# A change to a kernel

A Trainium2 kernel in Tile for eight cores. Each change is traced through the code before it is run; then its result is given, and at the end why.

## The inputs

From the reference program:

~~~python
kernel_name = 'mk_macaron_d1_jaxref_r8_ecfd3b'
~~~

The reference program's inputs, by name, type and shape, before any split over the cores:

~~~text
L0_attn_x: bfloat16 [8, 256, 128]
L0_attn_Wq: bfloat16 [512, 128]
L0_attn_Wk: bfloat16 [512, 128]
L0_attn_Wv: bfloat16 [1024, 128]
L0_attn_Wg: bfloat16 [1024, 128]
L0_attn_Wo: bfloat16 [128, 1024]
L0_attn_gn_weight: bfloat16 [1024]
L0_attn_gn_bias: bfloat16 [1024]
L0_ffn_ln1_g: bfloat16 [128]
L0_ffn_ln1_b: bfloat16 [128]
L0_ffn_w_qkv: bfloat16 [128, 384]
L0_ffn_b_qkv: bfloat16 [384]
L0_ffn_w_o: bfloat16 [128, 128]
L0_ffn_b_o: bfloat16 [128]
L0_ffn_ln2_g: bfloat16 [128]
L0_ffn_ln2_b: bfloat16 [128]
L0_ffn_gate_w: bfloat16 [128, 8]
L0_ffn_gate_b: bfloat16 [8]
L0_ffn_W1: bfloat16 [8, 128, 512]
L0_ffn_b1: bfloat16 [8, 512]
L0_ffn_W2: bfloat16 [8, 512, 128]
L0_ffn_b2: bfloat16 [8, 128]
~~~

## The kernel

This version passes the check below.

~~~python
import numpy as np
import ml_dtypes
import concourse.bass as bass
import concourse.tile as tile
from concourse import mybir
F32 = mybir.dt.float32
BF = mybir.dt.bfloat16
I32 = mybir.dt.int32
AF = mybir.ActivationFunctionType
ALU = mybir.AluOpType
AX = mybir.AxisListType
EPS = 1e-5
LIMIT = 60.0
SC = 8.0 ** -0.5
CF = 0.25
KB = 1.0 / (128.0 * CF)
MESH = ("core_a", "core_b", "hbm")
def input_shard_spec():
    return {"L0_attn_x": (MESH, None, None)}
def _tables():
    p = np.arange(128)
    t = np.arange(256, dtype=np.float64)
    inv = 1.0 / 10000.0 ** ((p % 32) * 2 / 64.0)
    ang = t[None, :] * inv[:, None]
    sgn = np.where(p % 64 < 32, -1.0, 1.0)[:, None]
    tab = np.zeros((128, 4, 2, 2, 256))
    for ot in range(4):
        h = ot * 2 + p // 64
        s = np.log2(1.0 - 2.0 ** (-5.0 - h))
        gq = 2.0 ** (t[None, :] * s[:, None]) / 8.0
        gk = 2.0 ** (-t[None, :] * s[:, None])
        tab[:, ot, 0, 0] = np.cos(ang) * gq
        tab[:, ot, 0, 1] = np.sin(ang) * gq * sgn
        tab[:, ot, 1, 0] = np.cos(ang) * gk
        tab[:, ot, 1, 1] = np.sin(ang) * gk * sgn
    return tab.reshape(128, -1).astype(np.float32).astype(ml_dtypes.bfloat16)
def kernel(tc, ins, outs):
    nc = tc.nc
    out = outs[0]
    I = {k.replace("L0_", ""): v for k, v in ins.items()}
    with tc.sbuf_pool(name="w", bufs=1) as W, tc.sbuf_pool(name="act", bufs=1) as P, \
            tc.sbuf_pool(name="rot", bufs=3) as R2, \
            tc.psum_pool(name="pa", bufs=2) as PA, tc.psum_pool(name="pb", bufs=4) as PB:
        cnt = [0]
        def pa(dt=F32):
            cnt[0] += 1
            return PA.tile([128, 1024], dt, tag="A", name=f"pa{cnt[0]}")
        def pb(dt=F32, n=512):
            cnt[0] += 1
            return PB.tile([128, n], dt, tag="B", name=f"pb{cnt[0]}")
        def sb(shape, dt, name):
            cnt[0] += 1
            return P.tile(shape, dt, name=f"{name}_{cnt[0]}")
        def wt(shape, dt, name):
            return W.tile(shape, dt, name=name)
        body(nc, tc, I, W, R2, pa, pb, sb, wt)
        x3 = body.x3
        every = W.tile([128, 8, 256], BF, name="every")
        with tc.collective(replica_groups=[list(range(8))], shared_outs=[every[:]], sems=1) as cc:
            (recv,) = cc.sems
            cc.remote_dma_broadcast_einops(every[:], x3[:], remote_sem=recv, repeat="R p f -> S p R f")
            cc.wait_inc(recv, 16, acquire=[every[:]])
        ov = out[:, :, :].rearrange("r (p a) d -> p r a d", a=2)
        nc.sync.dma_start(out=ov, in_=every[:].rearrange("p r (a d) -> p r a d", a=2))
def body(nc, tc, I, W, R2, pa, pb, sb, wt):
    V, S, G, T = nc.vector, nc.scalar, nc.gpsimd, nc.tensor
    with tc.manual_schedule():
        S.preload_act_table_set("natural_log_exp_and_others")
        tab_d = nc.inline_tensor(_tables(), name="tab_d")
        x0 = wt([128, 2, 128], BF, "x0")
        nc.sync.dma_start(out=x0[:], in_=I["attn_x"][0].rearrange("(p a) d -> p a d", a=2))
        vb = wt([128, 8], BF, "vb")
        vg = wt([8, 2, 128], BF, "vg")
        def vload(eng, c0, name, n=1):
            eng.dma_start(out=vb[:, c0:c0 + n], in_=I[name].rearrange("(c p) -> p c", p=128),
                          allow_slow_non_contiguous=True)
        vload(nc.sync, 0, "ffn_ln1_g")
        vload(nc.sync, 1, "ffn_ln1_b")
        wqkv = wt([128, 384], BF, "wqkv")
        nc.sync.dma_start(out=wqkv[:], in_=I["ffn_w_qkv"][:, :])
        vload(nc.sync, 2, "ffn_b_qkv", 3)
        w1 = wt([128, 8, 512], BF, "w1")
        w2 = wt([128, 8, 4, 128], BF, "w2")
        def wload(dst, name, e, pat, **kw):
            nc.sync.dma_start(out=dst[:, e], in_=I[name][e].rearrange(pat, **kw))
        vload(nc.sync, 5, "ffn_ln2_g")
        vload(nc.sync, 6, "ffn_ln2_b")
        wo_f = wt([128, 128], BF, "wo_f")
        nc.sync.dma_start(out=wo_f[:], in_=I["ffn_w_o"][:, :])
        woTf = wt([128, 128], BF, "woTf")
        nc.sync.dma_start_transpose(out=woTf[:], in_=I["ffn_w_o"][:, :])
        vload(nc.sync, 7, "ffn_b_o")
        b1b = wt([128, 8, 512], BF, "b1b")
        def b1load(e):
            nc.sync.dma_start(out=b1b[:, e, :].rearrange("p e f -> p (e f)"),
                              in_=I["ffn_b1"][e].rearrange("e f -> (e f)").rearrange("(o n) -> o n", o=1)
                              .to_broadcast([128, 2048]))
        wload(w1, "ffn_W1", slice(0, 4), "e d f -> d e f")
        b1load(slice(0, 4))
        gw_b = wt([128, 8], BF, "gw_b")
        nc.sync.dma_start(out=gw_b[:], in_=I["ffn_gate_w"][:, :])
        gb_bc = wt([128, 8], BF, "gb_bc")
        nc.sync.dma_start(out=gb_bc[:], in_=I["ffn_gate_b"].rearrange("(o d) -> o d", o=1).to_broadcast([128, 8]))
        b2r = wt([8, 128], BF, "b2r")
        nc.sync.dma_start(out=b2r[:], in_=I["ffn_b2"][:, :])
        wload(w1, "ffn_W1", slice(4, 8), "e d f -> d e f")
        b1load(slice(4, 8))
        wload(w2, "ffn_W2", slice(0, 4), "e (p j) d -> p e j d", j=4)
        wload(w2, "ffn_W2", slice(4, 8), "e (p j) d -> p e j d", j=4)
        nv = wt([128, 8, 128], BF, "nv")
        nc.sync.dma_start(out=nv[:], in_=I["attn_Wv"].rearrange("(a p) i -> p a i", p=128))
        wqT = wt([128, 2, 2, 512], BF, "wqT")
        nc.sync.dma_start_transpose(out=wqT[:, 0, 0, :], in_=I["attn_Wq"][:, :])
        nc.sync.dma_start_transpose(out=wqT[:, 1, 0, :], in_=I["attn_Wk"][:, :])
        wgT = wt([128, 1024], BF, "wgT")
        nc.sync.dma_start_transpose(out=wgT[:], in_=I["attn_Wg"][:, :])
        tab = wt([128, 4, 2, 2, 256], BF, "tab")
        nc.sync.dma_start(out=tab[:].rearrange("p a b c t -> p (a b c t)"), in_=tab_d[:, :])
        woT = wt([128, 8, 128], BF, "woT")
        nc.sync.dma_start_transpose(out=woT[:], in_=I["attn_Wo"][:, :])
        nc.sync.dma_start(out=vg[:, 0, :], in_=I["attn_gn_weight"].rearrange("(a b) -> a b", b=128))
        nc.sync.dma_start(out=vg[:, 1, :], in_=I["attn_gn_bias"].rearrange("(a b) -> a b", b=128))
        ones = wt([128, 128], BF, "ones")
        m16 = wt([128, 16], BF, "m16")
        ident = wt([128, 128], BF, "ident")
        epsc = wt([128, 2], F32, "epsc")
        warm = wt([128, 512], BF, "warm")
        M16 = wt([128, 16, 128], BF, "M16")
        cen = wt([128, 128], BF, "cen")
        identf = wt([128, 128], F32, "identf")
        cmask = wt([128, 128], BF, "cmask")
        sel = wt([128, 8, 128], BF, "sel")
        ebig = wt([128, 8, 128], BF, "ebig")
        v9s = [wt([128, 2, 16, 9], BF, f"v9_{i}") for i in range(2)]
        safes = [wt([128, 2, 128], BF, f"safe{i}") for i in range(2)]
        V.memset(ones[:], 1.0)
        G.affine_select(out=m16[:], in_=ones[:, 0:16], pattern=[[-8, 16]], compare_op=ALU.is_ge, fill=0.0, base=0,
                        channel_multiplier=1)
        G.affine_select(out=m16[:], in_=m16[:], pattern=[[8, 16]], compare_op=ALU.is_ge, fill=0.0, base=7,
                        channel_multiplier=-1)
        G.affine_select(out=ident[:], in_=ones[:], pattern=[[-1, 128]], compare_op=ALU.is_equal, fill=0.0, base=0,
                        channel_multiplier=1)
        V.memset(epsc[:, 0:1], EPS)
        V.memset(epsc[:, 1:2], EPS * EPS)
        V.memset(warm[:], 0.0)
        for i in range(2):
            h8 = slice(8 * i, 8 * i + 8)
            V.tensor_copy(M16[:, h8, :], m16[:, h8].unsqueeze(2).to_broadcast([128, 8, 128]))
        def heat(n):
            wp = pb()
            for _ in range(n):
                T.matmul(wp[:], lhsT=warm[:, 0:128], rhs=warm[:], start=True, stop=True)
        heat(7)
        vc = wt([128, 7], F32, "vc")
        def col(i):
            return vc[:, i:i + 1]
        def early_pool():
            G.memset(v9s[0][:], 1.0)
            G.tensor_copy(identf[:], ident[:])
            G.tensor_scalar_add(cen[:], ident[:], -1.0 / 128)
            G.tensor_copy(vc[:, 5:7], vb[:, 5:7])
            G.tensor_scalar_mul(bkb[:], vb[:, 6:7], KB)
            G.tensor_scalar(LC[:], cen[:], col(5), bkb[:], ALU.mult, ALU.add)
            for i, c in enumerate((4, 6, 7)):
                G.tensor_copy(cb_[:, i, :], vb[:, c:c + 1].to_broadcast([128, 128]))
            G.memset(safes[0][:], 0.0)
        def gate_pool():
            G.tensor_scalar_mul(gwg[:], gw_b[:], col(5))
        def late_pool():
            G.memset(safes[1][:], 0.0)
            G.memset(v9s[1][:], 1.0)
            G.memset(ebig[:], 0.0)
            G.memset(ebig[:].rearrange("p h c -> p (h c)")[:, 0:1024:129], 1.0 / 128)
            G.affine_select(out=sel[:], in_=ones[:].unsqueeze(1).to_broadcast([128, 8, 128]),
                            pattern=[[-1, 8], [0, 128]], compare_op=ALU.is_equal, fill=0.0, base=0,
                            channel_multiplier=1)
            G.affine_select(out=cmask[:], in_=ones[:], pattern=[[1, 128]], compare_op=ALU.is_ge, fill=0.0, base=0,
                            channel_multiplier=-1)
        w1a = wt([128, 8, 512], BF, "w1a")
        LC = wt([128, 128], BF, "LC")
        bkb = wt([128, 1], F32, "bkb")
        gwg = wt([128, 8], F32, "gwg")
        bobs = wt([128, 264], F32, "bobs")
        bobc, bob, gbb = bobs[:, 0:128], bobs[:, 128:256], bobs[:, 256:264]
        woc = wt([128, 128], BF, "woc")
        cb_ = wt([128, 3, 128], BF, "colb")
        def prep_w1(e, eng=None):
            ps = pb()
            T.matmul(ps[:], lhsT=LC[:], rhs=w1[:, e, :], start=True, stop=True)
            V.scalar_tensor_tensor(w1a[:, e, :], b1b[:, e, :], KB, ps[:], ALU.mult, ALU.add)
        def prep_woc():
            ps = pb()
            T.matmul(ps[:, 0:128], lhsT=woTf[:], rhs=cen[:], start=True, stop=True)
            S.copy(woc[:], ps[:, 0:128])
        def prep_small():
            ps = pb()
            T.matmul(ps[:, 0:128], lhsT=cb_[:, 0, :], rhs=woc[:], start=True, stop=False)
            T.matmul(ps[:, 0:128], lhsT=cb_[:, 2, :], rhs=cen[:], start=False, stop=True)
            T.matmul(ps[:, 128:256], lhsT=cb_[:, 0, :], rhs=wo_f[:], start=True, stop=False)
            T.matmul(ps[:, 128:256], lhsT=cb_[:, 2, :], rhs=ident[:], start=False, stop=True)
            T.matmul(ps[:, 256:264], lhsT=cb_[:, 1, :], rhs=gw_b[:], start=True, stop=False)
            T.matmul(ps[:, 256:264], lhsT=ident[:], rhs=gb_bc[:], start=False, stop=True)
            V.tensor_copy(bobs[:], ps[:, 0:264])
        wvT = wt([128, 8, 128], BF, "wvT")
        wow = wt([128, 8, 128], BF, "wow")
        wob = wt([128, 8, 128], BF, "wob")
        gnc = wt([128, 2, 8], F32, "gnc")
        def prep_rot():
            for w in range(2):
                o = wqT[:, w, 0, :].rearrange("p (b s i) -> p b s i", s=2, i=32)
                r = wqT[:, w, 1, :].rearrange("p (b s i) -> p b s i", s=2, i=32)
                for s in range(2):
                    G.tensor_copy(r[:, :, s, :], o[:, :, 1 - s, :])
        def prep_wv(half):
            ps = pb()
            for h in range(4):
                T.matmul(ps[:, 128 * h:128 * h + 128], lhsT=nv[:, 4 * half + h, :], rhs=cen[:], start=True, stop=True)
            V.tensor_copy(wvT[:, 4 * half:4 * half + 4, :].rearrange("p a b -> p (a b)"), ps[:])
        def prep_wo():
            ps = pb(BF, 1024)
            for i in range(2):
                T.transpose(ps[:, 8 * i:8 * i + 8], vg[:, i, :], ident[0:8, 0:8])
            V.tensor_copy(gnc[:].rearrange("p a b -> p (a b)"), ps[:, 0:16])
            for dst, i in ((wow, 0), (wob, 1)):
                G.tensor_tensor(out=dst[:], in0=woT[:], in1=gnc[:, i, :].unsqueeze(2).to_broadcast([128, 8, 128]),
                                op=ALU.mult)
        def stats(xt, mv, a):
            st = sb([128, 6], F32, "st")
            V.bn_stats(out=st[:], in_=xt[:, a, :])
            V.bn_aggr(out=mv[:, a, :], in_=st[:])
        def rstd(dst, src, scale=1.0, bias=None):
            l = sb([128, src.shape[-1]], F32, "l")
            S.activation(l[:], src, AF.Ln, bias=epsc[:, 0:1] if bias is None else bias, scale=scale)
            S.activation(dst, l[:], AF.Exp, scale=-0.5)
        def ffn(xin, n, fills, last):
            fills = dict(fills)
            def fill(k):
                for f in fills.get(k, ()):
                    f()
            q_ = lambda a: slice(128 * a, 128 * a + 128)
            mv = sb([128, 2, 2], F32, "mv")
            r2 = sb([128, 2], F32, "r2")
            r1 = sb([128, 2], F32, "r1")
            h = sb([128, 2, 128], BF, "h")
            hT = sb([128, 256], BF, "hT")
            hp = [pb(BF, 1024) for _ in range(2)]
            qs = sb([128, 256], BF, "qs")
            kT = sb([128, 256], BF, "kT")
            q16 = sb([128, 2, 16, 128], BF, "q16")
            xp = sb([128, 2, 128], F32, "xp")
            v9 = v9s[n]
            if n == 1:
                heat(7)
            for a in range(2):
                stats(xin, mv, a)
                rstd(r2[:, a:a + 1], mv[:, a, 1:2], 1.0 + EPS, epsc[:, 1:2])
            rstd(r1[:], mv[:, :, 1])
            for a in range(2):
                V.tensor_scalar(h[:, a, :], xin[:, a, :], mv[:, a, 0:1], r2[:, a:a + 1], ALU.subtract, ALU.mult)
                T.transpose(hp[a][:, 0:128], h[:, a, :], ident[:])
            if n == 0:
                V.tensor_copy(vc[:, 0:5], vb[:, 0:5])
            def mask_q(a, g, eng=V):
                eng.tensor_tensor(out=q16[:, a, 4 * g:4 * g + 4, :], in0=M16[:, 4 * g:4 * g + 4, :],
                                  in1=qs[:, q_(a)].unsqueeze(1).to_broadcast([128, 4, 128]), op=ALU.mult)
            V.tensor_scalar(hT[:, q_(0)], hp[0][:, 0:128], col(0), col(1), ALU.mult, ALU.add)
            S.activation(hT[:, q_(1)], hp[1][:, 0:128], AF.Identity, bias=col(1), scale=col(0))
            qp = [pb(), pb()]
            kp = pa()
            vp = pa()
            for a in range(2):
                T.matmul(qp[a][:, 0:128], lhsT=wqkv[:, 0:128], rhs=hT[:, q_(a)], start=True, stop=True)
                T.matmul(kp[:, 512 * a:512 * a + 128], lhsT=wqkv[:, 128:256], rhs=hT[:, q_(a)], start=True, stop=True)
            for a in range(2):
                T.matmul(vp[:, 512 * a:512 * a + 128], lhsT=hT[:, q_(a)], rhs=wqkv[:, 256:384], start=True, stop=True)
            for a in range(2):
                V.tensor_scalar(xp[:, a, :], xin[:, a, :], mv[:, a, 0:1], r1[:, a:a + 1], ALU.subtract, ALU.mult)
                if a == 0:
                    V.tensor_scalar_add(qs[:, 0:128], qp[0][:, 0:128], col(2))
                    mask_q(0, 0)
                    mask_q(0, 1)
            S.copy(kT[:, 0:128], kp[:, 0:128])
            S.copy(kT[:, 128:256], kp[:, 512:640])
            S.activation(qs[:, 128:256], qp[1][:, 0:128], AF.Identity, bias=col(2))
            for a in range(2):
                S.copy(v9[:, a, :, 0:8], vp[:, 512 * a:512 * a + 128].rearrange("p (h d) -> p h d", d=8))
            fill(6)
            for g in range(4):
                mask_q(1, g, G)
            PT = sb([128, 2, 2, 16, 128], BF, "PT")
            on = sb([128, 2, 128], BF, "on")
            safe = safes[n]
            fl = sb([128, 1], I32, "fl")
            xpc = sb([128, 2, 128], F32, "xpc")
            bx = sb([128, 2, 128], F32, "bx")
            sps = {}
            def sc(c):
                a, hg, kt = c // 4, (c // 2) % 2, c % 2
                sps[c] = sp = pa()
                for i in range(2):
                    g = 2 * hg + i
                    T.matmul(sp[:, 512 * i:512 * i + 512], lhsT=kT[:, q_(kt)],
                             rhs=q16[:, a, 4 * g:4 * g + 4, :].rearrange("p h q -> p (h q)"), start=True, stop=True)
            def ex(c):
                a, hg, kt = c // 4, (c // 2) % 2, c % 2
                S.activation(PT[:, kt, a, 8 * hg:8 * hg + 8, :].rearrange("p h q -> p (h q)"), sps[c][:], AF.Exp,
                             scale=SC)
            avs = {}
            def av(a, hg):
                if hg == 0:
                    avs[a] = pb()
                v = avs[a][:, 0:144].rearrange("p (h c) -> p h c", c=9)
                for i in range(8 * hg, 8 * hg + 8):
                    for kt in range(2):
                        T.matmul(v[:, i, :], lhsT=PT[:, kt, a, i, :], rhs=v9[:, kt, i, :], start=(kt == 0),
                                 stop=(kt == 1))
                hs = slice(8 * hg, 8 * hg + 8)
                rc = R2.tile([128, 8], F32, name="rcf")
                V.reciprocal(rc[:], v[:, hs, 8])
                V.tensor_tensor(out=on[:, a, 64 * hg:64 * hg + 64].rearrange("p (h c) -> p h c", c=8),
                                in0=v[:, hs, 0:8], in1=rc[:].unsqueeze(2).to_broadcast([128, 8, 8]), op=ALU.mult)
            def select(a, hs):
                V.copy_predicated(on[:, a, hs], fl[:, 0:1].to_broadcast([128, hs.stop - hs.start]), safe[:, a, hs])
            def bound():
                aq = sb([128, 2], F32, "aq")
                V.tensor_reduce(out=aq[:, 0:1], in_=qs[:], axis=AX.X, op=ALU.max, apply_absolute_value=True)
                V.tensor_reduce(out=aq[:, 1:2], in_=kT[:], axis=AX.X, op=ALU.max, apply_absolute_value=True)
                pr = sb([128, 128], BF, "pr")
                V.tensor_scalar(pr[:], ones[:], aq[:, 0:1], aq[:, 1:2], ALU.mult, ALU.mult)
                bp = pb()
                T.matmul(bp[:, 0:16], lhsT=pr[:], rhs=m16[:], start=True, stop=True)
                bm = sb([128, 1], F32, "bm")
                V.tensor_reduce(out=bm[:], in_=bp[:, 0:16], axis=AX.X, op=ALU.max)
                V.tensor_scalar(fl[:], bm[:], LIMIT / SC, None, ALU.is_gt)
            def fallback():
                rv = nc.values_load(fl[0:1, 0:1], min_val=0, max_val=1)
                with tc.If(rv != 0):
                    with tc.For_i(0, 16) as hd:
                        sp = pb()
                        tp = pb(BF, 1024)
                        for a in range(2):
                            T.matmul(sp[:, 0:256], lhsT=q16[:, a, bass.ds(hd, 1), :].rearrange("p h q -> p (h q)"),
                                     rhs=kT[:], start=True, stop=True)
                            nm = R2.tile([128, 1], F32, name="nm")
                            V.tensor_reduce(out=nm[:], in_=sp[:, 0:256], axis=AX.X, op=ALU.max, negate=True)
                            V.tensor_scalar_mul(nm[:], nm[:], SC)
                            pe = R2.tile([128, 256], BF, name="pe")
                            S.activation(pe[:], sp[:, 0:256], AF.Exp, bias=nm[:], scale=SC)
                            for kt in range(2):
                                T.transpose(tp[:, q_(kt)], pe[:, q_(kt)], ident[:])
                            pt = R2.tile([128, 256], BF, name="pts")
                            V.tensor_copy(pt[:], tp[:, 0:256])
                            avp = sp[:, 256:265]
                            for kt in range(2):
                                T.matmul(avp, lhsT=pt[:, q_(kt)],
                                         rhs=v9[:, kt, bass.ds(hd, 1), :].rearrange("p h c -> p (h c)"),
                                         start=(kt == 0), stop=(kt == 1))
                            rc = R2.tile([128, 1], F32, name="rc")
                            V.reciprocal(rc[:], sp[:, 264:265])
                            V.tensor_scalar_mul(safe[:, a, bass.ds(hd * 8, 8)], sp[:, 256:264], rc[:])
            oT = sb([128, 256], BF, "oT")
            yT, hf, hb = {}, {}, {}
            def o_T(a):
                op = pb(BF, 1024)
                T.transpose(op[:, 0:128], on[:, a, :], ident[:])
                V.tensor_copy(oT[:, q_(a)], op[:, 0:128])
            def y_0(a):
                yT[a] = pb()
                T.matmul(yT[a][:, 0:128], lhsT=xpc[:, a, :], rhs=identf[:], start=True, stop=False)
            def y_T(a):
                T.matmul(yT[a][:, 0:128], lhsT=woc[:], rhs=oT[:, q_(a)], start=False, stop=True)
            sy = {}
            def sq(a):
                sy[a] = sb([128, 128], BF, "sqy")
                S.activation(sy[a][:], yT[a][:, 0:128], AF.Square)
            def sumsq(a):
                T.matmul(yT[a][:, 128:256], lhsT=ones[:], rhs=sy[a][:], start=True, stop=True)
            rb = {}
            def rs(a):
                rb[a] = sb([128, 128], F32, "rb")
                rstd(rb[a][:], yT[a][:, 128:256], 1.0 / 128)
            def hh(a):
                hf[a] = sb([128, 128], F32, "hf")
                V.tensor_tensor(out=hf[a][:], in0=yT[a][:, 0:128], in1=rb[a][:], op=ALU.mult)
                hb[a] = sb([128, 128], BF, "hb")
                V.tensor_scalar_add(hb[a][:], hf[a][:], CF)
            lp, ew, acc = {}, {}, sb([128, 2, 128], F32, "acc")
            def gate_mm(a):
                lp[a] = pb()
                T.matmul(lp[a][:, 256:264], lhsT=hf[a][:], rhs=gwg[:], start=True, stop=True)
            gt, ge = {}, {}
            def gate1(a):
                gt[a] = sb([128, 16], F32, "lg")
                V.tensor_tensor(out=gt[a][:, 0:8], in0=lp[a][:, 256:264], in1=gbb, op=ALU.add)
                V.max(out=gt[a][:, 8:16], in_=gt[a][:, 0:8])
                sh = sb([128, 10], F32, "sh")
                G.tensor_scalar(sh[:], gt[a][:, 0:10], gt[a][:, 8:9], None, ALU.subtract)
                ge[a] = sb([128, 10], F32, "eg")
                S.activation(ge[a][:], sh[:], AF.Exp)
            def gate2(a):
                em = sb([128, 8], F32, "em")
                mk = sb([128, 8], F32, "mk")
                G.tensor_scalar(mk[:], gt[a][:, 0:8], gt[a][:, 9:10], None, ALU.is_ge)
                G.tensor_tensor(out=em[:], in0=mk[:], in1=ge[a][:, 0:8], op=ALU.mult)
                den = sb([128, 1], F32, "den")
                V.tensor_scalar(den[:], ge[a][:, 9:10], 2.0, 2.0, ALU.mult, ALU.add)
                rd = sb([128, 1], F32, "rd")
                V.reciprocal(rd[:], den[:])
                ew[a] = sb([128, 8], F32, "ew")
                V.tensor_scalar_mul(ew[a][:], em[:], rd[:])
            ewT = {}
            def base1(a):
                T.transpose(lp[a][0:8, 128:256], ew[a][:], identf[:])
                ewT[a] = sb([8, 128], BF, "ewT")
                V.tensor_scalar_mul(ewT[a][:], lp[a][0:8, 128:256], 2.0)
            def base2(a):
                T.matmul(lp[a][:, 0:128], lhsT=oT[:, q_(a)], rhs=wo_f[:], start=True, stop=False)
                T.matmul(lp[a][:, 0:128], lhsT=ewT[a][:], rhs=b2r[:], start=False, stop=True)
                V.scalar_tensor_tensor(acc[:, a, :], lp[a][:, 0:128], 0.5, bx[:, a, :], ALU.mult, ALU.add)
            up, hid, dn = {}, {}, {}
            def up_(a, u):
                up[a, u] = p = pa()
                for i in range(2):
                    for j in range(4):
                        T.matmul(p[:, 512 * i + 128 * j:512 * i + 128 * j + 128],
                                 lhsT=w1a[:, 2 * u + i, :].rearrange("p (c j) -> p j c", j=4)[:, j, :], rhs=hb[a][:],
                                 start=True, stop=True)
                hid[a, u] = R2.tile([128, 2, 512], BF, name="hid")
            def act(a, u, split=False):
                hflat = hid[a, u][:].rearrange("p e f -> p (e f)")
                if split:
                    S.activation(hid[a, u][:, 0, :], up[a, u][:, 0:512], AF.Relu)
                    V.tensor_scalar_max(hid[a, u][:, 1, :], up[a, u][:, 512:1024], 0.0)
                else:
                    S.activation(hflat, up[a, u][:], AF.Relu)
            def dn_(a, u):
                dn[a, u] = p = pb()
                for i in range(2):
                    for j in range(4):
                        T.matmul(p[:, q_(i)], lhsT=hid[a, u][:, i, 128 * j:128 * j + 128], rhs=w2[:, 2 * u + i, j, :],
                                 start=(j == 0), stop=(j == 3))
            res = acc if not last else wt([128, 256], BF, "mine")
            def comb(a, u):
                for i in range(2):
                    e = 2 * u + i
                    dst = acc[:, a, :]
                    if last and e == 7:
                        dst = res[:, q_(a)]
                    V.scalar_tensor_tensor(dst, dn[a, u][:, q_(i)], ew[a][:, e:e + 1], acc[:, a, :], ALU.mult, ALU.add)
            sc(0)
            ex(0)
            mask_q(0, 2)
            mask_q(0, 3)
            sc(1)
            ex(1)
            fill(0)
            sc(2)
            ex(2)
            bound()
            sc(3)
            ex(3)
            av(0, 0)
            sc(4)
            ex(4)
            fill(1)
            for a in range(2):
                G.tensor_tensor(out=xpc[:, a, :], in0=xp[:, a, :], in1=bobc, op=ALU.add)
            fallback()
            sc(5)
            av(0, 1)
            select(0, slice(0, 128))
            ex(5)
            sc(6)
            ex(6)
            y_0(0)
            o_T(0)
            fill(2)
            sc(7)
            y_T(0)
            sq(0)
            ex(7)
            sumsq(0)
            rs(0)
            G.tensor_tensor(out=bx[:], in0=xp[:], in1=bob.unsqueeze(1).to_broadcast([128, 2, 128]), op=ALU.add)
            G.tensor_scalar_mul(bx[:], bx[:], 0.5)
            G.tensor_tensor(out=bx[:], in0=bx[:], in1=xin[:], op=ALU.add)
            av(1, 0)
            select(1, slice(0, 64))
            fill(3)
            hh(0)
            up_(0, 0)
            av(1, 1)
            select(1, slice(64, 128))
            act(0, 0)
            y_0(1)
            up_(0, 1)
            o_T(1)
            gate_mm(0)
            y_T(1)
            gate1(0)
            dn_(0, 0)
            act(0, 1)
            sq(1)
            sumsq(1)
            gate2(0)
            fill(5)
            rs(1)
            up_(0, 2)
            base1(0)
            act(0, 2)
            hh(1)
            dn_(0, 1)
            base2(0)
            up_(0, 3)
            comb(0, 0)
            gate_mm(1)
            act(0, 3)
            gate1(1)
            comb(0, 1)
            dn_(0, 2)
            up_(1, 0)
            gate2(1)
            act(1, 0)
            comb(0, 2)
            dn_(0, 3)
            base1(1)
            up_(1, 1)
            act(1, 1, True)
            comb(0, 3)
            base2(1)
            dn_(1, 0)
            fill(4)
            up_(1, 2)
            act(1, 2, True)
            comb(1, 0)
            dn_(1, 1)
            up_(1, 3)
            act(1, 3, True)
            comb(1, 1)
            dn_(1, 2)
            dn_(1, 3)
            comb(1, 2)
            comb(1, 3)
            return res
        rt = {}
        def ret_ln(x1, a):
            if not rt:
                rt["h"] = sb([128, 2, 128], BF, "rh")
                rt["hT"] = sb([128, 256], BF, "rhT")
                rt["mv"] = sb([128, 2, 2], F32, "rmv")
                rt["rr"] = sb([128, 2], F32, "rrr")
            h, hT, mv, rr = rt["h"], rt["hT"], rt["mv"], rt["rr"]
            hp = pb(BF, 1024)
            stats(x1, mv, a)
            rstd(rr[:, a:a + 1], mv[:, a, 1:2])
            V.tensor_scalar(h[:, a, :], x1[:, a, :], mv[:, a, 0:1], rr[:, a:a + 1], ALU.subtract, ALU.mult)
            T.transpose(hp[:, 0:128], h[:, a, :], ident[:])
            V.tensor_copy(hT[:, a:256:2], hp[:, 0:128])
        def retention(x1, pre):
            heat(8)
            for a in range(2):
                ret_ln(x1, a)
            hT = rt["hT"]
            qk = sb([128, 4, 2, 256], BF, "qk")
            vt = sb([128, 2, 8, 128], BF, "vt")
            sg = sb([128, 8, 256], BF, "sg")
            ST = sb([128, 8, 3, 128], BF, "ST")
            sqo = sb([128, 8, 256], BF, "sqo")
            og = sb([128, 8, 256], BF, "og")
            u = sb([128, 8, 256], BF, "u")
            tmps, rps, sps = {}, {}, {}
            def rotm(ot, w):
                rps[ot, w] = ps = pb()
                for c in range(2):
                    T.matmul(ps[:, 256 * c:256 * c + 256], lhsT=wqT[:, w, c, 128 * ot:128 * ot + 128], rhs=hT[:],
                             start=True, stop=True)
            def rotv(ot, w):
                if w == 0:
                    tmps[ot] = R2.tile([128, 2, 2, 256], BF, name="rtmp")
                V.tensor_tensor(out=tmps[ot][:, w], in0=rps[ot, w][:].rearrange("p (c t) -> p c t", c=2),
                                in1=tab[:, ot, w], op=ALU.mult)
            def rota(ot, eng=G):
                eng.tensor_tensor(out=qk[:, ot], in0=tmps[ot][:, :, 0, :], in1=tmps[ot][:, :, 1, :], op=ALU.add)
            def gate(i):
                ps = pb()
                for k in range(2):
                    T.matmul(ps[:, 256 * k:256 * k + 256], lhsT=wgT[:, 256 * i + 128 * k:256 * i + 128 * k + 128],
                             rhs=hT[:], start=True, stop=True)
                S.activation(sg[:, 2 * i:2 * i + 2, :].rearrange("p a t -> p (a t)"), ps[:], AF.Silu)
            def val(c, a):
                ps = pb()
                T.matmul(ps[:], lhsT=hT[:, 128 * a:128 * a + 128],
                         rhs=wvT[:, 4 * c:4 * c + 4, :].rearrange("p a b -> p (a b)"), start=True, stop=True)
                S.copy(vt[:, a, 4 * c:4 * c + 4, :].rearrange("p a b -> p (a b)"), ps[:])
            def score(ot):
                ps = pa()
                for i in range(2):
                    rs_ = slice(64 * i, 64 * i + 64)
                    T.matmul(ps[:, 512 * i:512 * i + 256], lhsT=qk[rs_, ot, 1, 0:128], rhs=qk[rs_, ot, 0, :],
                             start=True, stop=True)
                for i in range(2):
                    rs_ = slice(64 * i, 64 * i + 64)
                    T.matmul(ps[:, 512 * i + 256:512 * i + 384], lhsT=qk[rs_, ot, 1, 128:256],
                             rhs=qk[rs_, ot, 0, 128:256], start=True, stop=True)
                sps[ot] = ps[:].rearrange("p (h b t) -> p h b t", h=2, b=4)
            def mask(ot):
                p4 = sps[ot]
                V.tensor_tensor(out=ST[:, 2 * ot:2 * ot + 2, 0:3:2, :], in0=p4[:, :, 0:3:2, :],
                                in1=cmask[:].unsqueeze(1).unsqueeze(1).to_broadcast([128, 2, 2, 128]), op=ALU.mult)
                S.copy(ST[:, 2 * ot:2 * ot + 2, 1, :], p4[:, :, 1, :])
            ops = {}
            def outp(ot):
                ps = pb()
                for i in range(2):
                    hd = 2 * ot + i
                    T.matmul(ps[:, 256 * i:256 * i + 256], lhsT=vt[:, 0, hd, :],
                             rhs=ST[:, hd, 0:2, :].rearrange("p a t -> p (a t)"), start=True, stop=True)
                    T.matmul(ps[:, 256 * i + 128:256 * i + 256], lhsT=vt[:, 1, hd, :], rhs=ST[:, hd, 2, :],
                             start=False, stop=True, skip_group_check=True)
                ops[ot] = ps
            def square(ot):
                ps = ops[ot]
                S.activation(sqo[:, 2 * ot:2 * ot + 2, :].rearrange("p a t -> p (a t)"), ps[:], AF.Square)
                V.tensor_tensor(out=og[:, 2 * ot:2 * ot + 2, :].rearrange("p a t -> p (a t)"), in0=ps[:],
                                in1=sg[:, 2 * ot:2 * ot + 2, :].rearrange("p a t -> p (a t)"), op=ALU.mult)
            pvs, r8s, prs = {}, {}, {}
            def var(half, first, last):
                if first:
                    pvs[half] = pb()
                for hd in range(4 * half + (0 if first else 2), 4 * half + (4 if last else 2)):
                    T.matmul(pvs[half][:, 0:256], lhsT=ebig[:, hd, :], rhs=sqo[:, hd, :], start=(hd == 4 * half),
                             stop=(hd == 4 * half + 3))
            def rnorm(half):
                lv = sb([128, 256], F32, "lv")
                S.activation(lv[:], pvs[half][:, 0:256], AF.Ln, bias=epsc[:, 0:1])
                r8s[half] = r8 = sb([128, 256], BF, "r8")
                S.activation(r8[:], lv[:], AF.Exp, scale=-0.5)
            def bcast(half):
                prs[half] = pr = pa()
                for k in range(4):
                    T.matmul(pr[:, 256 * k:256 * k + 256], lhsT=sel[:, 4 * half + k, :], rhs=r8s[half][:], start=True,
                             stop=True)
            def unorm(half):
                pr = prs[half]
                for k in range(2):
                    hs = slice(4 * half + 2 * k, 4 * half + 2 * k + 2)
                    V.tensor_tensor(out=u[:, hs, :].rearrange("p a t -> p (a t)"),
                                    in0=og[:, hs, :].rearrange("p a t -> p (a t)"),
                                    in1=pr[:, 512 * k:512 * k + 512], op=ALU.mult)
            yp = [None, None]
            def proj(a, srcs, wts, heads, last=False):
                if yp[a] is None:
                    yp[a] = pb()
                    fst = True
                else:
                    fst = False
                for hd in heads:
                    T.matmul(yp[a][:, 0:128], lhsT=srcs[:, hd, a:256:2], rhs=wts[:, hd, :], start=fst,
                             stop=last and hd == heads[-1])
                    fst = False
            S.preload_act_table_set("silu_and_others")
            rotm(0, 0)
            rotm(0, 1)
            gate(0)
            rotv(0, 0)
            rotv(0, 1)
            rota(0)
            rotm(1, 0)
            gate(1)
            rotm(1, 1)
            gate(2)
            rotv(1, 0)
            rotv(1, 1)
            rota(1)
            gate(3)
            rotm(2, 0)
            val(0, 0)
            val(0, 1)
            rotm(2, 1)
            rotv(2, 0)
            score(0)
            mask(0)
            S.preload_act_table_set("natural_log_exp_and_others")
            rotv(2, 1)
            rota(2)
            rotm(3, 0)
            rotm(3, 1)
            score(1)
            mask(1)
            outp(0)
            rotv(3, 0)
            rotv(3, 1)
            rota(3)
            square(0)
            val(1, 0)
            val(1, 1)
            outp(1)
            score(2)
            mask(2)
            square(1)
            outp(2)
            var(0, True, True)
            rnorm(0)
            score(3)
            mask(3)
            square(2)
            proj(0, sg, wob, range(8))
            bcast(0)
            unorm(0)
            outp(3)
            square(3)
            proj(1, sg, wob, range(8))
            var(1, True, True)
            rnorm(1)
            for a in range(2):
                proj(a, u, wow, range(0, 4))
            bcast(1)
            unorm(1)
            x2 = sb([128, 2, 128], F32, "x2")
            for a in range(2):
                proj(a, u, wow, range(4, 8), True)
                V.tensor_add(x2[:, a, :], yp[a][:, 0:128], x1[:, a, :])
            return x2
        early_pool()
        W1_ = lambda *es: [(lambda e=e: prep_w1(e)) for e in es]
        f1 = {
            6: [prep_woc, gate_pool],
            0: W1_(0),
            1: [prep_small] + W1_(1, 2),
            2: W1_(3),
            3: W1_(4, 5),
            5: W1_(6, 7) + [late_pool, prep_rot],
            4: [lambda: prep_wv(0), lambda: prep_wv(1), prep_wo],
        }
        x1 = ffn(x0, 0, f1, False)
        x2 = retention(x1, lambda: None)
        body.x3 = ffn(x2, 1, {}, True)
~~~

## The check

Each version is built for the chip and then run in the instruction-level simulator with its race detector on. The run must end, and the outputs must be finite and agree with the reference within bounds. A version can fail by a data race, a semaphore race, a deadlock, NaN or inf, wrong values, a read of memory that it has not written, or a refusal by the build. The simulator fills memory that was never written with NaN and refuses most reads of bytes that still belong to an earlier tile. Tile gives a tile its slot at its first write; tiles of one tag take their slots in the order in which the code first writes them, while other ready work may be reordered; a deadlock over slots is found when the kernel is built. The race detector takes semaphore waits and drains, with what follows from them, as order. Queue order serves between TensorE's matmuls and transposes, except in the row-tile case below; on another engine it does not order a compute instruction's write after an earlier compute instruction's read, whatever the distance. It also counts as data races, when nothing orders them, two engines on one PSUM bank and 32-partition quadrant, reads included; two matmuls from different row tiles of one tiling mode into one bank and quadrant; and two Pool instructions in which different Q7 cores both read or both write the same 16 partitions, the cores being counted from each operand's start partition. A wait on an engine's compute instruction covers its earlier compute instructions. Most reads of SBUF or PSUM bytes last written under another tensor's name are refused, padding included.

## Change 1, to the kernel above

~~~diff
--- before.py
+++ after.py
@@ -85,25 +85,25 @@
             nc.sync.dma_start(out=dst[:, e], in_=I[name][e].rearrange(pat, **kw))
         vload(nc.sync, 5, "ffn_ln2_g")
         vload(nc.sync, 6, "ffn_ln2_b")
-        wo_f = wt([128, 128], BF, "wo_f")
-        nc.sync.dma_start(out=wo_f[:], in_=I["ffn_w_o"][:, :])
-        woTf = wt([128, 128], BF, "woTf")
-        nc.sync.dma_start_transpose(out=woTf[:], in_=I["ffn_w_o"][:, :])
-        vload(nc.sync, 7, "ffn_b_o")
         b1b = wt([128, 8, 512], BF, "b1b")
         def b1load(e):
             nc.sync.dma_start(out=b1b[:, e, :].rearrange("p e f -> p (e f)"),
                               in_=I["ffn_b1"][e].rearrange("e f -> (e f)").rearrange("(o n) -> o n", o=1)
                               .to_broadcast([128, 2048]))
         wload(w1, "ffn_W1", slice(0, 4), "e d f -> d e f")
+        woTf = wt([128, 128], BF, "woTf")
+        nc.sync.dma_start_transpose(out=woTf[:], in_=I["ffn_w_o"][:, :])
+        wo_f = wt([128, 128], BF, "wo_f")
+        nc.sync.dma_start(out=wo_f[:], in_=I["ffn_w_o"][:, :])
+        vload(nc.sync, 7, "ffn_b_o")
         b1load(slice(0, 4))
         gw_b = wt([128, 8], BF, "gw_b")
         nc.sync.dma_start(out=gw_b[:], in_=I["ffn_gate_w"][:, :])
         gb_bc = wt([128, 8], BF, "gb_bc")
         nc.sync.dma_start(out=gb_bc[:], in_=I["ffn_gate_b"].rearrange("(o d) -> o d", o=1).to_broadcast([128, 8]))
+        wload(w1, "ffn_W1", slice(4, 8), "e d f -> d e f")
         b2r = wt([8, 128], BF, "b2r")
         nc.sync.dma_start(out=b2r[:], in_=I["ffn_b2"][:, :])
-        wload(w1, "ffn_W1", slice(4, 8), "e d f -> d e f")
         b1load(slice(4, 8))
         wload(w2, "ffn_W2", slice(0, 4), "e (p j) d -> p e j d", j=4)
         wload(w2, "ffn_W2", slice(4, 8), "e (p j) d -> p e j d", j=4)
@@ -215,7 +215,7 @@
             ps = pb()
             for h in range(4):
                 T.matmul(ps[:, 128 * h:128 * h + 128], lhsT=nv[:, 4 * half + h, :], rhs=cen[:], start=True, stop=True)
-            V.tensor_copy(wvT[:, 4 * half:4 * half + 4, :].rearrange("p a b -> p (a b)"), ps[:])
+            S.copy(wvT[:, 4 * half:4 * half + 4, :].rearrange("p a b -> p (a b)"), ps[:])
         def prep_wo():
             ps = pb(BF, 1024)
             for i in range(2):
@@ -314,6 +314,8 @@
                     for kt in range(2):
                         T.matmul(v[:, i, :], lhsT=PT[:, kt, a, i, :], rhs=v9[:, kt, i, :], start=(kt == 0),
                                  stop=(kt == 1))
+            def avn(a, hg):
+                v = avs[a][:, 0:144].rearrange("p (h c) -> p h c", c=9)
                 hs = slice(8 * hg, 8 * hg + 8)
                 rc = R2.tile([128, 8], F32, name="rcf")
                 V.reciprocal(rc[:], v[:, hs, 8])
@@ -321,14 +323,16 @@
                                 in0=v[:, hs, 0:8], in1=rc[:].unsqueeze(2).to_broadcast([128, 8, 8]), op=ALU.mult)
             def select(a, hs):
                 V.copy_predicated(on[:, a, hs], fl[:, 0:1].to_broadcast([128, hs.stop - hs.start]), safe[:, a, hs])
-            def bound():
+            bd = {}
+            def bound1():
                 aq = sb([128, 2], F32, "aq")
                 V.tensor_reduce(out=aq[:, 0:1], in_=qs[:], axis=AX.X, op=ALU.max, apply_absolute_value=True)
                 V.tensor_reduce(out=aq[:, 1:2], in_=kT[:], axis=AX.X, op=ALU.max, apply_absolute_value=True)
-                pr = sb([128, 128], BF, "pr")
-                V.tensor_scalar(pr[:], ones[:], aq[:, 0:1], aq[:, 1:2], ALU.mult, ALU.mult)
+                bd["pr"] = sb([128, 128], BF, "pr")
+                V.tensor_scalar(bd["pr"][:], ones[:], aq[:, 0:1], aq[:, 1:2], ALU.mult, ALU.mult)
+            def bound2():
                 bp = pb()
-                T.matmul(bp[:, 0:16], lhsT=pr[:], rhs=m16[:], start=True, stop=True)
+                T.matmul(bp[:, 0:16], lhsT=bd["pr"][:], rhs=m16[:], start=True, stop=True)
                 bm = sb([128, 1], F32, "bm")
                 V.tensor_reduce(out=bm[:], in_=bp[:, 0:16], axis=AX.X, op=ALU.max)
                 V.tensor_scalar(fl[:], bm[:], LIMIT / SC, None, ALU.is_gt)
@@ -385,6 +389,7 @@
                 hb[a] = sb([128, 128], BF, "hb")
                 V.tensor_scalar_add(hb[a][:], hf[a][:], CF)
             lp, ew, acc = {}, {}, sb([128, 2, 128], F32, "acc")
+            body.acc = acc
             def gate_mm(a):
                 lp[a] = pb()
                 T.matmul(lp[a][:, 256:264], lhsT=hf[a][:], rhs=gwg[:], start=True, stop=True)
@@ -393,10 +398,10 @@
                 gt[a] = sb([128, 16], F32, "lg")
                 V.tensor_tensor(out=gt[a][:, 0:8], in0=lp[a][:, 256:264], in1=gbb, op=ALU.add)
                 V.max(out=gt[a][:, 8:16], in_=gt[a][:, 0:8])
-                sh = sb([128, 10], F32, "sh")
-                G.tensor_scalar(sh[:], gt[a][:, 0:10], gt[a][:, 8:9], None, ALU.subtract)
                 ge[a] = sb([128, 10], F32, "eg")
-                S.activation(ge[a][:], sh[:], AF.Exp)
+                V.tensor_scalar(ge[a][:], gt[a][:, 0:10], gt[a][:, 8:9], None, ALU.subtract)
+            def gexp(a):
+                S.activation(ge[a][:], ge[a][:], AF.Exp)
             def gate2(a):
                 em = sb([128, 8], F32, "em")
                 mk = sb([128, 8], F32, "mk")
@@ -453,13 +458,15 @@
             mask_q(0, 3)
             sc(1)
             ex(1)
-            fill(0)
+            bound1()
             sc(2)
             ex(2)
-            bound()
+            bound2()
             sc(3)
             ex(3)
+            fill(0)
             av(0, 0)
+            avn(0, 0)
             sc(4)
             ex(4)
             fill(1)
@@ -468,67 +475,75 @@
             fallback()
             sc(5)
             av(0, 1)
+            avn(0, 1)
             select(0, slice(0, 128))
             ex(5)
             sc(6)
             ex(6)
+            fill(2)
             y_0(0)
             o_T(0)
-            fill(2)
+            fill(8)
             sc(7)
             y_T(0)
             sq(0)
             ex(7)
-            sumsq(0)
-            rs(0)
             G.tensor_tensor(out=bx[:], in0=xp[:], in1=bob.unsqueeze(1).to_broadcast([128, 2, 128]), op=ALU.add)
             G.tensor_scalar_mul(bx[:], bx[:], 0.5)
             G.tensor_tensor(out=bx[:], in0=bx[:], in1=xin[:], op=ALU.add)
+            heat(4)
+            sumsq(0)
+            rs(0)
             av(1, 0)
+            avn(1, 0)
             select(1, slice(0, 64))
+            heat(2)
+            av(1, 1)
+            hh(0)
+            avn(1, 1)
+            select(1, slice(64, 128))
+            y_0(1)
+            up_(0, 0)
+            act(0, 0)
             fill(3)
-            hh(0)
-            up_(0, 0)
-            av(1, 1)
-            select(1, slice(64, 128))
-            act(0, 0)
-            y_0(1)
-            up_(0, 1)
             o_T(1)
             gate_mm(0)
+            up_(0, 1)
             y_T(1)
+            sq(1)
             gate1(0)
+            gexp(0)
+            act(0, 1)
             dn_(0, 0)
-            act(0, 1)
-            sq(1)
+            gate2(0)
             sumsq(1)
-            gate2(0)
             fill(5)
             rs(1)
             up_(0, 2)
+            act(0, 2)
             base1(0)
-            act(0, 2)
-            hh(1)
             dn_(0, 1)
             base2(0)
+            comb(0, 0)
+            hh(1)
             up_(0, 3)
-            comb(0, 0)
             gate_mm(1)
+            comb(0, 1)
+            dn_(0, 2)
             act(0, 3)
             gate1(1)
-            comb(0, 1)
-            dn_(0, 2)
+            gexp(1)
             up_(1, 0)
+            act(1, 0)
             gate2(1)
-            act(1, 0)
             comb(0, 2)
             dn_(0, 3)
             base1(1)
             up_(1, 1)
-            act(1, 1, True)
+            act(1, 1)
             comb(0, 3)
+            dn_(1, 0)
             base2(1)
-            dn_(1, 0)
             fill(4)
             up_(1, 2)
             act(1, 2, True)
@@ -538,28 +553,30 @@
             act(1, 3, True)
             comb(1, 1)
             dn_(1, 2)
+            fill(7)
             dn_(1, 3)
             comb(1, 2)
             comb(1, 3)
             return res
         rt = {}
-        def ret_ln(x1, a):
+        def ret_ln1(x1, a):
             if not rt:
                 rt["h"] = sb([128, 2, 128], BF, "rh")
                 rt["hT"] = sb([128, 256], BF, "rhT")
                 rt["mv"] = sb([128, 2, 2], F32, "rmv")
                 rt["rr"] = sb([128, 2], F32, "rrr")
+            stats(x1, rt["mv"], a)
+            rstd(rt["rr"][:, a:a + 1], rt["mv"][:, a, 1:2])
+        def ret_ln2(x1, a):
             h, hT, mv, rr = rt["h"], rt["hT"], rt["mv"], rt["rr"]
             hp = pb(BF, 1024)
-            stats(x1, mv, a)
-            rstd(rr[:, a:a + 1], mv[:, a, 1:2])
             V.tensor_scalar(h[:, a, :], x1[:, a, :], mv[:, a, 0:1], rr[:, a:a + 1], ALU.subtract, ALU.mult)
             T.transpose(hp[:, 0:128], h[:, a, :], ident[:])
             V.tensor_copy(hT[:, a:256:2], hp[:, 0:128])
-        def retention(x1, pre):
-            heat(8)
-            for a in range(2):
-                ret_ln(x1, a)
+        def retention(x1):
+            heat(6)
+            ret_ln1(x1, 1)
+            ret_ln2(x1, 1)
             hT = rt["hT"]
             qk = sb([128, 4, 2, 256], BF, "qk")
             vt = sb([128, 2, 8, 128], BF, "vt")
@@ -666,28 +683,28 @@
             rotv(0, 1)
             rota(0)
             rotm(1, 0)
+            rotm(1, 1)
             gate(1)
-            rotm(1, 1)
             gate(2)
             rotv(1, 0)
             rotv(1, 1)
             rota(1)
+            rotm(2, 0)
+            rotm(2, 1)
+            score(0)
             gate(3)
-            rotm(2, 0)
             val(0, 0)
-            val(0, 1)
-            rotm(2, 1)
             rotv(2, 0)
-            score(0)
             mask(0)
-            S.preload_act_table_set("natural_log_exp_and_others")
             rotv(2, 1)
             rota(2)
-            rotm(3, 0)
-            rotm(3, 1)
+            val(0, 1)
+            S.preload_act_table_set("natural_log_exp_and_others")
             score(1)
             mask(1)
             outp(0)
+            rotm(3, 0)
+            rotm(3, 1)
             rotv(3, 0)
             rotv(3, 1)
             rota(3)
@@ -724,14 +741,16 @@
         early_pool()
         W1_ = lambda *es: [(lambda e=e: prep_w1(e)) for e in es]
         f1 = {
-            6: [prep_woc, gate_pool],
-            0: W1_(0),
-            1: [prep_small] + W1_(1, 2),
-            2: W1_(3),
-            3: W1_(4, 5),
-            5: W1_(6, 7) + [late_pool, prep_rot],
-            4: [lambda: prep_wv(0), lambda: prep_wv(1), prep_wo],
+            6: [prep_woc],
+            0: W1_(0, 1),
+            1: W1_(2) + [prep_small] + W1_(3),
+            2: W1_(4) + [gate_pool],
+            8: W1_(5),
+            3: W1_(6),
+            5: W1_(7) + [late_pool, prep_rot],
+            4: [lambda: ret_ln1(body.acc, 0), prep_wo],
+            7: [lambda: ret_ln2(body.acc, 0), lambda: prep_wv(0), lambda: prep_wv(1)],
         }
         x1 = ffn(x0, 0, f1, False)
-        x2 = retention(x1, lambda: None)
+        x2 = retention(x1)
         body.x3 = ffn(x2, 1, {}, True)
~~~

### Trace

1. Hunks, in order.
   - DMA list: `woTf`, `wo_f`, `vb` column 7 and the second half of `w1` change place on the sync queue.
   - `prep_wv`: the PSUM-to-`wvT` copy goes from `V` to `S`.
   - `av` splits into `av` (matmuls) and `avn` (normalise into `on`). `bound` splits into `bound1` and `bound2`, with `pr` kept in `bd`.
   - `body.acc = acc` is new.
   - `gate1` drops `sh`. `V` writes `ge`, and `gexp` exponentiates it in place.
   - The ffn schedule is reordered, with `heat(4)`, `heat(2)`, `fill(7)` and `fill(8)` added. This touches PSUM tags A (2 slots of two banks) and B (4 slots of one bank), and tag `hid` (3 slots).
   - `ret_ln` splits into `ret_ln1` and `ret_ln2`; row block 0 of the layer norm moves into the first ffn.
   - Retention order: `rotm`, `gate`, `score`, `val` move. The fill table `f1` changes.

2. DMA moves. All of these loads stay on `nc.sync`, and every consumer comes later in code: `prep_woc` reads `woTf`, `prep_small` reads `wo_f`, `early_pool` reads `vb[:, 7:8]`. Could the moved transpose meet another transpose stream? Every `dma_start_transpose` is issued by `nc.sync`, one stream, and the Trainium skill says a transpose beside ordinary DMAs needs nothing.

3. `S.copy(wvT..., ps[:])`: ScalarE may read PSUM, and the output is bf16 in SBUF, so the narrow-PSUM-write rule does not apply. `wvT` is first read by `val(0, 0)` in retention, after `fill(7)` writes both halves. Legal and in time.

4. Does the `av`/`avn` split let PE write a bank while `V` reads it? The code order is `av(1, 0)`, `avn(1, 0)`, `select`, `heat(2)`, `av(1, 1)`, `hh(0)`, `avn(1, 1)`. `avs[1]` is one tile, so `av(1, 1)` writes the tile that `avn(1, 0)` reads, and same-bank accesses of two engines within a tensor are serialised. Each head still runs `start=(kt == 0)` then stop before the next head, so a bit clear by a later head hits only finished sums. Closed.

5. `bound1` runs after `ex(1)`. Both halves of `qs` and `kT` were written before `fill(6)`. `bd["pr"]` is written before `bound2` reads it, and `fl` is written before `fallback()`.

6. `gate1`: `gt[:, 0:10]` spans the logits and the two greatest values, written by the add and `V.max`. `ge` has ten columns and all are written. `gexp(0)` follows `gate1(0)` and precedes `gate2(0)`; the same holds for a=1. The in-place Exp uses the same access pattern on both sides, and the cross-engine order is a tracked dependency. Same arithmetic as with `sh`.

7. Tag B: are there ever more than four tiles live at a first write?
   - `fill(1)` to `fallback()`: `avs[0]` is live, plus `sp` and `tp` in the loop: 3.
   - After `avn(0, 1)`: `yT[0]`, with `op`, the `prep_w1(5)` tile and the heat tile passing through.
   - `av(1, 0)` to `av(1, 1)`: `yT[0]`, `avs[1]`, heat: 3. `hh(0)` frees `yT[0]`, and `avn(1, 1)` frees `avs[1]`.
   - `fill(5)`: `yT[1]`, `lp[0]`, `dn[0,0]` and the `prep_w1(7)` tile: exactly 4.
   - `dn_(0, 1)`: again 4, with the `prep_w1(7)` tile freed. Its only reader is the `V` add to `w1a[:, 7]`, earlier on `V` than anything that waits for `dn[0,1]`.
   - `base2(0)`, `comb(0, 0)` and `hh(1)` then free three before `gate_mm(1)`.
   - `fill(7)`: `dn[1,2]`, `hp`, two `prep_wv` tiles: 4. `dn_(1, 3)` needs one back; `hp` goes with the `hT` copy on `V`, ahead of `comb(1, 2)`.
   No cycle.

8. Tag A and `hid`. `up_(0, 2)` needs `act(0, 0)`, `up_(0, 3)` needs `act(0, 1)`, `up_(1, 0)` needs `act(0, 2)`, `up_(1, 1)` needs `act(0, 3)`; all are earlier. For `hid`, `act(0, 3)` reuses the slot read by `dn_(0, 0)`, `act(1, 0)` that of `dn_(0, 1)`, `act(1, 1)` that of `dn_(0, 2)`; `act(1, 3)` reuses that of `dn_(1, 0)`. Each reader comes earlier in code.

9. Could the in-order engines cross-wait in the middle? PE runs `gate_mm(0)`, `up_(0, 1)`, `y_T(1)`, `dn_(0, 0)`, `sumsq(1)`. ScalarE runs `act(0, 0)`, `sq(1)`, `gexp(0)`, `act(0, 1)`. `sq(1)` needs `y_T(1)`; `sumsq(1)` needs `sq(1)`; `gexp(0)` needs only `gate1(0)`. At the end, the transpose in `ret_ln2` waits on `V` after `comb(1, 1)`, which needs `dn_(1, 1)`, issued earlier on PE. Every wait points backwards.

10. Weights before use. `w1a` slices: 0 and 1 in fill 0; 2 and 3 in fill 1; 4 in fill 2; 5 in fill 8; 6 in fill 3; 7 in fill 5. `up_(0, 0)` needs 0–1, `up_(0, 1)` 2–3, `up_(0, 2)` 4–5, `up_(0, 3)` 6–7; all are written by then. `gwg`, now in `fill(2)`, precedes `gate_mm(0)`. `prep_small` follows `prep_woc` and precedes the `xpc` adds. In the second ffn the fills are empty and these tiles persist.

11. Does `ret_ln1(body.acc, 0)` read an unfinished `acc`? `fill(4)` stands after `comb(0, 3)`, the last write to `acc[:, 0, :]`; later combs write `acc[:, 1, :]`. The lambda is evaluated inside the first ffn, where `body.acc` is already set, and `rt` exists before that call. `ret_ln2` writes the even columns of `rhT`, and retention's a=1 calls write the odd ones, so `hT` is complete before `rotm(0, 0)`. Ln and Exp for a=1 precede the silu preload.

12. PSUM groups. Between `y_0(0)` and `y_T(0)`, `o_T(0)`, `fill(8)` and `sc(7)` write other tiles. `sumsq(0)` clears bits in the `yT[0]` bank only after `y_T(0)` stopped, and nothing accumulates there afterwards. `comb(0, 0)` follows `base2(0)`, which first writes `acc[:, 0]`; `comb(1, 0)` likewise follows `base2(1)`.

13. Retention, tag B: `rotm(1, 0)`, `rotm(1, 1)`, `gate(1)`, `gate(2)` make 4; `rotm(2, 0)`, `rotm(2, 1)`, `gate(3)`, `val(0, 0)` make 4. With `outp(0)` live, `rotm(3, 0)` and `rotm(3, 1)` make 3, plus the `val(0, 1)` tile that `S.copy` frees. `score(0)` follows `rota(0)`, and its two 64-row halves go to different banks. `gate(3)`, the last Silu, precedes the natural-log preload. `rtmp` for ot=3 needs `rota(0)`, long past.

14. Forecast. The riskiest new access is the early layer norm on `acc` block 0 in `fill(4)`; `comb(0, 3)` before it closes that. A tight slot count, four B tiles at `fill(5)`, fits the 4 slots, and the `prep_w1(7)` reader is earlier than anything that waits for `dn[0,1]`. No fault was found, and the change should pass.

Verdict before the run: it passes the check (chance of passing: 90 in 100).

### Result

The version passed the check.

## Why change 1 passed

A near version read memory that it had not written, or went out of bounds:

~~~text
concourse.bass_interp.WorkerFailure: Worker process crashed during simulation: 1 (exit code 1), 2 (exit code 1), 3 (exit code 1), 4 (exit code 1), 5 (exit code 1), 6 (exit code 1), 7 (exit code 1), 8 (exit code 1)
Worker 1 raised RuntimeError: Attempt to read data for sbuf tensor gwg_192 (id: 42) accessed memory that's uninitialized
(The other workers' errors are in this exception's `raised`, and on stderr.)
~~~

From that version to this one:

~~~diff
--- before.py
+++ after.py
@@ -745,8 +745,8 @@
             0: W1_(0, 1),
             1: W1_(2) + [prep_small] + W1_(3),
-            2: W1_(4),
+            2: W1_(4) + [gate_pool],
             8: W1_(5),
             3: W1_(6),
-            5: W1_(7) + [gate_pool, late_pool, prep_rot],
+            5: W1_(7) + [late_pool, prep_rot],
             4: [lambda: ret_ln1(body.acc, 0), prep_wo],
             7: [lambda: ret_ln2(body.acc, 0), lambda: prep_wv(0), lambda: prep_wv(1)],
~~~

The place where it could most easily have broken is `gwg`. `gate_pool` is its only writer: `G.tensor_scalar_mul(gwg[:], gw_b[:], col(5))`. Its first reader is `gate_mm(0)`, with `rhs=gwg[:]`. The change moves `gate_pool` out of fill 6 and also puts `gate_mm(0)` ahead of `up_(0, 1)`, after `fill(3)` and `o_T(1)`. Dependencies follow code order, so a write that stands after the read gives the read nothing to wait for.

The line that keeps it right is `2: W1_(4) + [gate_pool],`. `fill(2)` stands after `ex(6)`, well before `gate_mm(0)`.

In the near version `gate_pool` stood in fill 5, and `fill(5)` comes after `gate_mm(0)`, `gate1(0)`, `gate2(0)` and `sumsq(1)`. `gate_mm(0)` therefore read bytes that nothing had written, and its run stopped with "sbuf tensor gwg_192 ... accessed memory that's uninitialized". The two versions differ only in where `gate_pool` is listed. The message does not name the reading instruction; `gate_mm(0)` is the only read of `gwg` that stands ahead of `fill(5)` in code order.

The deciding rule, that a read of unwritten memory is refused, comes from the check and the message; the fill order comes from the code. `late_pool` and `prep_rot` stay in fill 5, since their outputs are first used later, in the second ffn or in retention.

On a chip. No chip run of this version is shown, and a pass in the simulator leaves that open.

The trace in hindsight. Step 10 decided it: "`gwg`, now in `fill(2)`, precedes `gate_mm(0)`" is the line that the near version breaks.

Step 7's counts are right: "`fill(5)`: `yT[1]`, `lp[0]`, `dn[0,0]` and the `prep_w1(7)` tile: exactly 4" is right, and "again 4, with the `prep_w1(7)` tile freed" leaves `yT[1]`, `lp[0]`, `dn[0,0]` and `dn[0,1]`, which is also four, so it stands.

Step 12's "nothing accumulates there afterwards" holds for `yT[0]`. 

The riskiest access named in step 14, `ret_ln1` on `acc`, is also sound; the near version failed on `gwg` instead. The pass settles the slot doubts of steps 7, 8 and 13 for the build.

To carry over. When preparation work is moved between numbered fill lists and the main schedule is reordered too, place each prepared tile's writer against its first reader in the new call order, since a writer that comes later in code gives the read nothing to wait for.
